# A change to a kernel

A Trainium2 kernel in raw Bass. Each change is traced through the code before it is run; then its result is given, and at the end why.

## The inputs

From the reference program:

~~~python
kernel_name = 'mk_prb_d1_jaxref_r8_8176f8'
_drawn_inputs = setup_inputs
def setup_inputs(seed: int=0):
    np.random.seed(seed)
    _w = jnp.asarray
    def _L0_attn_setup():
        import jax, jax.numpy as jnp
        import numpy as np
        B, S, D, H, DH = (4, 256, 128, 16, 64)
        SCALE = 1.0 / DH ** 0.5
        LN_EPS = 1e-05
        def _layer_norm(x, gamma, beta):
            mu = jnp.mean(x, axis=-1, keepdims=True)
            var = jnp.mean(jnp.square(x - mu), axis=-1, keepdims=True)
            return gamma * (x - mu) * jax.lax.rsqrt(var + LN_EPS) + beta
        key = jax.random.key(seed)
        ks = jax.random.split(key, 5)
        h = jax.random.normal(ks[0], (B, S, D), dtype=jnp.float32)
        Wq = SCALE * jax.random.normal(ks[1], (D, H * DH), dtype=jnp.float32)
        Wk = SCALE * jax.random.normal(ks[2], (D, H * DH), dtype=jnp.float32)
        Wv = SCALE * jax.random.normal(ks[3], (D, H * DH), dtype=jnp.float32)
        Wo = SCALE * jax.random.normal(ks[4], (H * DH, D), dtype=jnp.float32)
        gamma = jnp.ones((D,), dtype=jnp.float32)
        beta = jnp.zeros((D,), dtype=jnp.float32)
        return {'h': h, 'Wq': Wq, 'Wk': Wk, 'Wv': Wv, 'Wo': Wo, 'gamma': gamma, 'beta': beta}
    _L0_attn_in = _L0_attn_setup()
    def _L0_ffn_setup():
        import jax, jax.numpy as jnp
        import numpy as np
        D_MODEL, D_FF, N_EXPERTS, TOP_K = (128, 256, 8, 2)
        B, S = (2, 256)
        key = jax.random.key(seed)
        ks = jax.random.split(key, 6)
        sd = 1.0 / np.sqrt(D_MODEL)
        sf = 1.0 / np.sqrt(D_FF)
        return {'x': jax.random.normal(ks[0], (B, S, D_MODEL), jnp.float32), 'router_w': jax.random.normal(ks[1], (N_EXPERTS, D_MODEL), jnp.float32) * sd, 'gate_w': jax.random.normal(ks[2], (N_EXPERTS, D_MODEL, D_FF), jnp.float32) * sd, 'gate_b': jnp.zeros((N_EXPERTS, D_FF), jnp.float32), 'up_w': jax.random.normal(ks[3], (N_EXPERTS, D_MODEL, D_FF), jnp.float32) * sd, 'up_b': jnp.zeros((N_EXPERTS, D_FF), jnp.float32), 'down_w': jax.random.normal(ks[4], (N_EXPERTS, D_FF, D_MODEL), jnp.float32) * sf, 'down_b': jnp.zeros((N_EXPERTS, D_MODEL), jnp.float32)}
    _L0_ffn_in = _L0_ffn_setup()
    _d = {'L0_attn_h': _L0_attn_in['h'], 'L0_attn_Wq': _L0_attn_in['Wq'], 'L0_attn_Wk': _L0_attn_in['Wk'], 'L0_attn_Wv': _L0_attn_in['Wv'], 'L0_attn_Wo': _L0_attn_in['Wo'], 'L0_attn_gamma': _L0_attn_in['gamma'], 'L0_attn_beta': _L0_attn_in['beta'], 'L0_ffn_router_w': _L0_ffn_in['router_w'], 'L0_ffn_gate_w': _L0_ffn_in['gate_w'], 'L0_ffn_gate_b': _L0_ffn_in['gate_b'], 'L0_ffn_up_w': _L0_ffn_in['up_w'], 'L0_ffn_up_b': _L0_ffn_in['up_b'], 'L0_ffn_down_w': _L0_ffn_in['down_w'], 'L0_ffn_down_b': _L0_ffn_in['down_b']}
    _x0 = _d['L0_attn_h']
    _d['L0_attn_h'] = jax.random.normal(jax.random.fold_in(jax.random.key(seed), 1), (4, 512, 128), dtype=_x0.dtype)
    del _x0
    return _d
def setup_inputs(seed=0):
    import zlib
    import numpy as np
    out = dict(_drawn_inputs(seed))
    spreads = {'L0_attn_gamma': (1.0, 0.2),
     'L0_attn_beta': (0.0, 0.1),
     'L0_ffn_gate_b': (0.0, 0.339),
     'L0_ffn_up_b': (0.0, 0.336),
     'L0_ffn_down_b': (0.0, 0.1)}
    factors = {}
    for name, (base, spread) in spreads.items():
        noise = np.random.default_rng([zlib.crc32(name.encode()), seed]).standard_normal(out[name].shape)
        drawn = base * np.exp(spread * noise) if base else spread * noise
        out[name] = jnp.asarray(drawn.astype(out[name].dtype))
    for name, factor in factors.items():
        out[name] = (out[name] * factor).astype(out[name].dtype)
    return out
~~~

## The kernel

This version passes the check below. Parts that the changes do not touch are left out, as marked.

~~~python
from contextlib import ExitStack
import concourse.bass as bass
from concourse import mybir
ALU = mybir.AluOpType
ACT = mybir.ActivationFunctionType
AX = mybir.AxisListType
F32 = mybir.dt.float32
F32R = mybir.dt.float32r
P = 128
B, S, D = 4, 512, 128
T = B * S
NT = T // P
TB = S // P
DH = 64
NP = 8
E = 8
F = 256
NF = F // P
EPS = 1e-5
SCALE = DH ** -0.5
def layer_kernel(nc: bass.Bass, x, wq, wk, wv, wo, gamma, beta, router_w,
                 gate_w, gate_b, up_w, up_b, down_w, down_b, out):
    xr = x.rearrange("b (t p) d -> p (b t) d", p=P)
    outr = out.rearrange("b (t p) d -> p (b t) d", p=P)
    with ExitStack() as ctx:
        def sb(name, shape, dt=F32):
            return ctx.enter_context(nc.sbuf_tensor(name, shape, dt))
        def sem(name):
            return ctx.enter_context(nc.semaphore(name))
# ... lines 30 to 37 left out
        gb = sb("gb", [P, 2, D])
# ... lines 39 to 41 left out
        biast = sb("biast", [P, 2, E * NF])
# ... lines 43 to 50 left out
        grow = sb("grow", [1, 2, D])
        rw_hi = sb("rw_hi", [P, E], F32R)
        rw_lo = sb("rw_lo", [P, E], F32R)
        wqk_hi = sb("wqk_hi", [P, 2, NP * P], F32R)
        wqk_lo = sb("wqk_lo", [P, 2, NP * P], F32R)
        wv_hi = sb("wv_hi", [P, NP * P], F32R)
        wv_lo = sb("wv_lo", [P, NP * P], F32R)
        wo_sb = sb("wo_sb", [P, NP, D])
        v_now = sb("v_now", [P, TB, NP * P])
        k_hi = sb("k_hi", [P, 2, S], F32R)
        k_lo = sb("k_lo", [P, 2, S], F32R)
        q_hi = sb("q_hi", [P, 2, S], F32R)
        q_lo = sb("q_lo", [P, 2, S], F32R)
        shift = sb("shift", [P, 2, S], F32R)
        q_top = sb("q_top", [P, 2, P])
        probs = sb("probs", [P, 2, TB, 2, S])
        psums = sb("psums", [P, 3, 2, S])
        o_norm = sb("o_norm", [P, S])
        inv_den = sb("inv_den", [P, S])
# ... lines 70 to 81 left out
        wv_in = raw[:, 2 * NP * P:3 * NP * P]
        bias_rows, router_rows = rows[0:2 * E * NF, 0, :], rows[0:E, 1, :]
        psum = ctx.enter_context(nc.psum_tensor("psum", [P, 8, 512], F32))
        sc_bank, mx_bank = 0, 4
        v_bank = k_bank = 6
        q_bank = 7
        o_psum = psum[:, 6, :]
        den_psum = psum[:, 7, :]
        turned = psum[:, mx_bank, 0:P]
        turn_bank = 5
        rows_bank = 3
        gate_bank, down_bank, probt_bank = 0, 4, 6
        x_loaded = [sem(f"x_loaded{b}") for b in range(B)]
        wv_loaded = sem("wv_loaded")
        rows_loaded = sem("rows_loaded")
        wqk_loaded = sem("wqk_loaded")
# ... lines 98 to 112 left out
        xt_lo_ready = sem("xt_lo_ready")
        rows_turned = sem("rows_turned")
        rows_kept = sem("rows_kept")
        logits_ready = sem("logits_ready")
        logits_kept = sem("logits_kept")
        v_ready = sem("v_ready")
        v_kept = sem("v_kept")
# ... lines 120 to 127 left out
        qk_ready = sem("qk_ready")
        hi_ready = sem("hi_ready")
        lo_ready = sem("lo_ready")
# ... lines 131 to 133 left out
        shift_ready = sem("shift_ready")
        scores_ready = sem("scores_ready")
        probs_ready = sem("probs_ready")
# ... lines 137 to 139 left out
        o_copied = sem("o_copied")
# ... lines 141 to 143 left out
        inv_ready = sem("inv_ready")
        o_ready = sem("o_ready")
        wo_ready = sem("wo_ready")
        share_copied = sem("share_copied")
# ... lines 148 to 162 left out
        UNITS = NP * B
        LAST = UNITS - 1
        def slice_of(u):
            if u == 0:
                return None
            b, j = (u - 1) // NP, (u - 1) % NP
            if j < TB:
                return (TB * b + j, 1) if b else None
            return (TB * (b + 1) + j - TB, 0) if b + 1 < B else None
        def slices_before(u):
            return 2 * TB + sum(slice_of(i) is not None for i in range(u))
        def v_needed(u):
            b, pair = u // NP, u % NP
            return NP * b + (2 * TB if pair >= TB or b == 0 else TB)
        def share_bank(u):
            return 7 if u < LAST - 1 else 6
        block = ctx.enter_context(nc.Block())
        @block.tensor
        def _(pe):
            def turn(b, bank):
                for k in range(TB):
                    pe.wait_ge(xn_ready, TB * b + k + 1)
                    mm = pe.transpose(psum[:, bank, P * k:P * k + P], xn[:, TB * b + k, :], ident[:, :])
                mm.then_inc(xt_turned, 1)
            def turn_rows():
                pe.wait_ge(rows_loaded, 96)
                n = 2 * E * NF
                pe.transpose(psum[:, rows_bank, 0:n], bias_rows, ident[0:n, 0:n])
                pe.transpose(psum[:, rows_bank, 64:64 + E], router_rows, ident[0:E, 0:E])
                for a in range(2):
                    mm = pe.matmul(psum[:, rows_bank, 128 + D * a:128 + D * a + D], ones[0:1, :], grow[:, a, :],
                                   start=True, stop=True)
                mm.then_inc(rows_turned, 1)
            def project_v(t, half, bank):
                cols, tok = slice(512 * half, 512 * half + 512), slice(P * t, P * t + P)
                o = psum[:, bank, :]
                pe.matmul(o, xt_hi[:, tok], wv_hi[:, cols], start=True, stop=False)
                pe.matmul(o, xt_hi[:, tok], wv_lo[:, cols], start=False, stop=False)
                pe.matmul(o, xt_lo[:, tok], wv_hi[:, cols], start=False, stop=True).then_inc(v_ready, 1)
            def route_logits(b, bank):
                pe.wait_ge(xt_lo_ready, b + 1)
                for t in range(TB * b, TB * b + TB):
                    at = E * (t % TB)
                    o, tok = psum[:, bank, at:at + E], slice(P * t, P * t + P)
                    pe.matmul(o, xt_hi[:, tok], rw_hi[:, :], start=True, stop=False)
                    pe.matmul(o, xt_hi[:, tok], rw_lo[:, :], start=False, stop=False)
                    mm = pe.matmul(o, xt_lo[:, tok], rw_hi[:, :], start=False, stop=True)
                mm.then_inc(logits_ready, 1)
            def project(u):
                b, pair = u // NP, u % NP
                tok, cols = slice(S * b, S * b + S), slice(P * pair, P * pair + P)
                if pair == 0:
                    pe.wait_ge(xt_lo_ready, b + 1)
                if u == 0:
                    pe.wait_ge(w_split, 2)
                if u == 2:
                    pe.wait_ge(w_split_all, 1)
                for which, bank in ((1, k_bank), (0, q_bank)):
                    o = psum[:, bank, :]
                    if u >= 3:
                        pe.wait_ge(*((o_copied, u - 2) if which else (inv_ready, 2 * u - 5)))
                    elif u >= 1:
                        pe.wait_ge(lo_ready, 2 * u - which)
                    pe.matmul(o, wqk_hi[:, which, cols], xt_hi[:, tok], start=True, stop=False)
                    pe.matmul(o, wqk_lo[:, which, cols], xt_hi[:, tok], start=False, stop=False)
                    pe.matmul(o, wqk_hi[:, which, cols], xt_lo[:, tok], start=False, stop=True).then_inc(qk_ready, 1)
            def scores_for_max(u, qt):
                par = u % 2
                if qt == 0:
                    pe.wait_ge(hi_ready, 2 * u + 2)
                else:
                    pe.wait_ge(top_ready, 4 * u + qt)
                for h in range(2):
                    of = slice(DH * h, DH * h + DH)
                    mm = pe.matmul(psum[:, mx_bank + h, :], q_hi[of, par, P * qt:P * qt + P], k_hi[of, par, :],
                                   start=True, stop=True)
                mm.then_inc(top_scores, 1)
            def turn_max(u):
                pe.wait_ge(top_ready, 4 * u + 4)
                pe.transpose(turned, q_top[:, u % 2, :], ident[:, :]).then_inc(top_turned, 1)
            def scores(u, kt):
                par, keys = u % 2, slice(P * kt, P * kt + P)
                for n, (of_k, of_q) in enumerate(((k_hi, q_hi), (k_lo, q_hi), (k_hi, q_lo))):
                    for h in range(2):
                        of = slice(DH * h, DH * h + DH)
                        pe.matmul(psum[:, sc_bank + 2 * (kt % 2) + h, :], of_k[of, par, keys], of_q[of, par, :],
                                  start=(n == 0), stop=False)
            def scores_shift(u, kt):
                for h in range(2):
                    of = slice(DH * h, DH * h + DH)
                    mm = pe.matmul(psum[:, sc_bank + 2 * (kt % 2) + h, :], ones_r[of, :], shift[of, u % 2, :],
                                   start=False, stop=True)
                mm.then_inc(scores_ready, 1)
            def values(u, kt):
                pair, par = u % NP, u % 2
                for h in range(2):
                    at = P * pair + DH * h
                    mm = pe.matmul(o_psum[DH * h:DH * h + DH, :], v_now[:, kt, at:at + DH],
                                   probs[:, par, kt, h, :], start=(kt == 0), stop=(kt == TB - 1))
                if kt == TB - 1:
                    mm.then_inc(pv_done, 1)
            def denominators(u):
                pe.wait_ge(sums_ready, u + 1)
                if u >= 1:
                    pe.wait_ge(inv_ready, 2 * u)
                for h in range(2):
                    mm = pe.matmul(den_psum[DH * h:DH * h + DH, :], ones[:, 0:DH], psums[:, u % 2, h, :],
                                   start=True, stop=True)
                mm.then_inc(den_ready, 1)
            def last_denominators():
                pe.wait_ge(part_sums, 2 * LAST + 1)
                pe.wait_ge(inv_ready, 2 * LAST)
                for h in range(2):
                    parts = (psums[:, LAST % 2, h, :], probs[:, LAST % 2, 2, h, :], probs[:, LAST % 2, 3, h, :])
                    for i, part in enumerate(parts):
                        mm = pe.matmul(den_psum[DH * h:DH * h + DH, :], ones[:, 0:DH], part,
                                       start=(i == 0), stop=(i == len(parts) - 1))
                mm.then_inc(den_ready, 1)
            def output_share(u):
                pe.wait_ge(o_ready, u + 1)
                bank = share_bank(u)
                for t in range(TB):
                    mm = pe.matmul(psum[:, bank, P * t:P * t + P], o_norm[:, P * t:P * t + P],
                                   wo_sb[:, u % NP, :], start=True, stop=True)
                mm.then_inc(wo_ready, 1)
            def unit(u):
                more = u + 1 < UNITS
                pe.wait_ge(lo_ready, 2 * u + 2)
                pe.wait_ge(*((probs_ready, 4 * u - 1) if u else (v_kept, 2 * TB)))
                scores(u, 0)
                if u:
                    pe.wait_ge(probs_ready, 4 * u)
                scores(u, 1)
                pe.wait_ge(shift_ready, u + 1)
                scores_shift(u, 0)
                scores_shift(u, 1)
                if 3 <= u <= 5:
                    pe.wait_ge(xt_lo_ready, u - 1)
                if u == 0 or 6 <= u <= 8:
                    pe.wait_ge(logits_kept, u - 4 if u else 1)
                if more:
                    scores_for_max(u + 1, 0)
                    pe.wait_ge(lo_ready, 2 * u + 3)
                if slice_of(u):
                    project_v(*slice_of(u), v_bank)
                if more:
                    pe.wait_ge(lo_ready, 2 * u + 4)
                if u >= 2:
                    output_share(u - 2)
                if more:
                    scores_for_max(u + 1, 1)
                if u >= 1:
                    pe.wait_ge(v_kept, max(slices_before(u + 1), v_needed(u - 1)))
                    for kt in range(TB):
                        values(u - 1, kt)
                    if u >= 2:
                        pe.wait_ge(share_copied, u - 1)
                    denominators(u - 1)
                if more:
                    scores_for_max(u + 1, 2)
                pe.wait_ge(probs_ready, 4 * u + 1)
                scores(u, 2)
                scores_shift(u, 2)
                pe.wait_ge(probs_ready, 4 * u + 2)
                scores(u, 3)
                scores_shift(u, 3)
                if more:
                    scores_for_max(u + 1, 3)
                if u + 2 < UNITS:
                    project(u + 2)
                if more:
                    turn_max(u + 1)
                if 2 <= u <= 4:
                    turn(u - 1, turn_bank)
                if 5 <= u <= 7:
                    route_logits(u - 4, turn_bank)
            def turn_prob(b):
                if b:
                    pe.wait_ge(probt_kept, b)
                for k in range(TB):
                    mm = pe.transpose(psum[0:E, probt_bank, P * k:P * k + P], prob[:, TB * b + k, :], ident[:, :])
                mm.then_inc(probt_turned, 1)
            def routed_bias(b):
                pe.wait_ge(probt_kept, b + 1)
                if b:
                    pe.wait_ge(bias_kept, b)
                for k in range(TB):
                    mm = pe.matmul(psum[:, probt_bank + 1, P * k:P * k + P], probt[:, P * k:P * k + P],
                                   down_bias[:, :], start=True, stop=True)
                mm.then_inc(bias_ready, 1)
# ... lines 353 to 363 left out
            def down(e, par, blk, first):
                n = 4 * e + blk
                pe.wait_ge(hid_ready, 2 * n + 2)
                if not (first and blk < 2):
                    pe.wait_ge(y_added, 4 * n - 4)
                for t in range(TB):
                    for c in range(NF):
                        mm = pe.matmul(psum[:, down_bank + blk % 2, P * t:P * t + P],
                                       hid[blk % 2][:, c, P * t:P * t + P], wd[par][:, c, :],
                                       start=(c == 0), stop=(c == NF - 1))
                mm.then_inc(down_ready, 1)
            def expert(e, par, first):
                pe.wait_ge(w_parted, 2 * e + 2)
                for blk in range(B):
                    for c in range(NF):
                        gate_up(e, par, blk, c, first)
                    if blk:
                        down(e, par, blk - 1, first)
                    elif not first:
                        down(e - 1, 1 - par, B - 1, False)
            pe.wait_ge(const_made, 3)
            turn_rows()
            turn(0, turn_bank)
            project(0)
            for t in range(TB):
                scores_for_max(0, t)
                if t == 0:
                    pe.wait_ge(wv_split, 2)
                for half in range(2):
                    n = 2 * t + half
                    if n == rows_bank:
                        pe.wait_ge(rows_kept, 4)
                    if n >= 4:
                        pe.wait_ge(v_kept, n - 3)
                    project_v(t, half, n % 4)
            turn_max(0)
            project(1)
            route_logits(0, turn_bank)
            for u in range(UNITS):
                unit(u)
            pe.wait_ge(o_copied, LAST)
            pe.wait_ge(probs_ready, 4 * LAST + 4)
            for kt in range(TB):
                values(LAST, kt)
            last_denominators()
            pe.wait_ge(o_copied, LAST + 1)
            output_share(LAST - 1)
            pe.wait_ge(w_parted, 2)
            gate_up(0, 0, 0, 0, True)
            gate_up(0, 0, 0, 1, True)
            gate_up(0, 0, 1, 0, True)
            gate_up(0, 0, 1, 1, True)
            pe.wait_ge(share_copied, LAST)
            output_share(LAST)
            down(0, 0, 0, True)
            for blk in range(2, B):
# ... lines 420 to 423 left out
            pe.wait_ge(prob_ready, 1)
            pe.wait_ge(share_copied, LAST + 1)
            pe.wait_ge(inv_ready, 2 * LAST + 2)
            for blk in range(B):
                for c in range(NF):
# ... lines 429 to 437 left out
        def _(act):
            def inverse_root(g, n):
                act.wait_ge(var_ready, n)
                act.activation(small[:, 1, g], small[:, 0, g], ACT.Ln).then_inc(var_log, 1)
                act.wait_ge(var_log, 1 if n == 1 else 2)
                act.activation(small[:, 2, g], small[:, 1, g], ACT.Exp, scale=-0.5).then_inc(root_ready, 1)
            def round_wv(half):
                cols = slice(512 * half, 512 * half + 512)
                act.activation(wv_hi[:, cols], wv_in[:, cols], ACT.Copy).then_inc(wv_rounded, 1)
            def copy_xt(b, bank):
                act.wait_ge(xt_turned, b + 1)
                act.activation(xt_hi[:, S * b:S * b + S], psum[:, bank, :], ACT.Copy).then_inc(xt_hi_ready, 1)
            def keep_v(n, t, half, bank):
                act.wait_ge(v_ready, n + 1)
                act.activation(v_now[:, t % TB, 512 * half:512 * half + 512], psum[:, bank, :], ACT.Copy)\
                   .then_inc(v_kept, 1)
            def keep_logits(b, bank):
                act.wait_ge(logits_ready, b + 1)
                act.activation(prob[:, TB * b:TB * b + TB, :].rearrange("p t e -> p (t e)"),
                               psum[:, bank, 0:TB * E], ACT.Copy).then_inc(logits_kept, 1)
            def upper(u):
                par = u % 2
                act.wait_ge(qk_ready, 2 * u + 1)
                act.activation(k_hi[:, par, :], psum[:, k_bank, :], ACT.Copy).then_inc(hi_ready, 1)
                act.wait_ge(qk_ready, 2 * u + 2)
                act.activation(q_hi[:, par, :], psum[:, q_bank, :], ACT.Copy).then_inc(hi_ready, 1)
            def copy_output(u):
                act.wait_ge(pv_done, u + 1)
                act.activation(o_raw[:, u % 2, :], o_psum, ACT.Copy).then_inc(o_copied, 1)
            def guess_inverse(u):
                act.wait_ge(den_ready, u + 1)
                act.activation(guess[:, :], den_psum, ACT.Ln).then_inc(log_ready, 1)
                act.wait_ge(log_ready, u + 1)
                act.activation(guess[:, :], guess[:, :], ACT.Exp, scale=-1.0).then_inc(guess_ready, 1)
            def copy_share(u):
                act.wait_ge(wo_ready, u + 1)
                if u >= 1:
                    act.wait_ge(added, u)
                act.activation(share[:, :], psum[:, share_bank(u), :], ACT.Copy).then_inc(share_copied, 1)
            def exponent(u, kt):
                act.wait_ge(scores_ready, 4 * u + kt + 1)
                bank = sc_bank + 2 * (kt % 2)
                act.activation(probs[:, u % 2, kt, :, :], psum[:, bank:bank + 2, :], ACT.Exp, scale=SCALE)\
                   .then_inc(probs_ready, 1)
            def unit(u):
                if u >= 2:
                    act.wait_ge(sums_ready, u - 1)
                if u == LAST:
                    act.wait_ge(shifted, 1)
                    act.activation(prob[:, :, :], prob[:, :, :], ACT.Exp).then_inc(exp_ready, 1)
                if u == 1:
                    act.wait_ge(w_split_all, 1)
                exponent(u, 0)
                if slice_of(u):
                    keep_v(slices_before(u), *slice_of(u), v_bank)
                exponent(u, 1)
                if u >= 2:
                    copy_share(u - 2)
                if u >= 1:
                    copy_output(u - 1)
                    guess_inverse(u - 1)
                exponent(u, 2)
                exponent(u, 3)
                if u + 2 < UNITS:
                    upper(u + 2)
                if 2 <= u <= 4:
                    copy_xt(u - 1, turn_bank)
                if 5 <= u <= 7:
                    keep_logits(u - 4, turn_bank)
                if u == 1:
                    inverse_root(slice(TB, NT), 4)
            def gate(e, par, blk, c):
                step = 8 * e + 2 * blk + c
                act.wait_ge(gate_ready, step + 1)
                if not (isinstance(e, int) and e == 0 and blk == 0):
                    act.wait_ge(hid_ready, step - 1)
                act.activation(gated[c], psum[:, gate_bank + 2 * c, :], ACT.Silu,
                               bias=bias_now[:, par, 0, c:c + 1]).then_inc(silu_ready, 1)
            def expert(e, par):
                act.wait_ge(bias_set, e + 1)
                for blk in range(B):
                    for c in range(NF):
                        gate(e, par, blk, c)
            act.dma_start(wv_in, wv).then_inc(wv_loaded, 16)
            act.preload_act_table_set("natural_log_exp_and_others")
            inverse_root(slice(0, TB), 1)
            act.wait_ge(wv_loaded, 16)
            round_wv(0)
            round_wv(1)
            copy_xt(0, turn_bank)
            upper(0)
            act.wait_ge(wqk_loaded, 32)
            act.activation(wqk_hi[:, :, 2 * P:], wqk[:, :, 2 * P:], ACT.Copy).then_inc(wqk_rounded, 1)
            for n in range(2 * TB):
                keep_v(n, n // 2, n % 2, n % 4)
            upper(1)
            keep_logits(0, turn_bank)
            for u in range(UNITS):
                unit(u)
            copy_output(LAST)
            guess_inverse(LAST)
            copy_share(LAST - 1)
            act.wait_ge(bias_set, 1)
            for blk in range(B):
                for c in range(NF):
                    gate(0, 0, blk, c)
                if blk == 1:
                    copy_share(LAST)
            act.wait_ge(bias_set, 2)
            for blk in range(B):
# ... lines 548 to 550 left out
                if blk:
                    act.wait_ge(bias_ready, blk)
                act.activation(probt, psum[0:E, probt_bank, :], ACT.Copy).then_inc(probt_kept, 1)
                if blk == 2:
                    act.wait_ge(base_var, 1)
# ... lines 556 to 560 left out
        def _(dve):
# ... lines 562 to 587 left out
            def norm(b):
                for t in range(TB * b, TB * b + TB):
                    dve.scalar_tensor_tensor(out=xn[:, t, :], in0=rest[:, t, :], scalar=mv[:, t, 0:1],
                                             in1=small[:, 2, t:t + 1].to_broadcast([P, D]),
                                             op0=ALU.subtract, op1=ALU.mult).then_inc(xn_ready, 1)
            def lower_xt(b, bank):
                dve.wait_ge(xt_hi_ready, b + 1)
                dve.tensor_tensor(xt_lo[:, S * b:S * b + S], psum[:, bank, :],
                                  xt_hi[:, S * b:S * b + S].bitcast(F32), ALU.subtract).then_inc(xt_lo_ready, 1)
            def keep_rows():
                dve.wait_ge(rows_turned, 1)
                dve.tensor_copy(biast[:, :, :].rearrange("p a n -> p (a n)"), psum[:, rows_bank, 0:2 * E * NF])\
                   .then_inc(rows_kept, 1)
                dve.tensor_copy(rw_hi[:, :], psum[:, rows_bank, 64:64 + E]).then_inc(rows_kept, 1)
                dve.tensor_copy(gb[:, :, :].rearrange("p a n -> p (a n)"), psum[:, rows_bank, 128:128 + 2 * D])\
                   .then_inc(rows_kept, 1)
                dve.wait_ge(rows_kept, 3)
                dve.tensor_tensor(rw_lo[:, :], psum[:, rows_bank, 64:64 + E], rw_hi[:, :].bitcast(F32), ALU.subtract)\
                   .then_inc(rows_kept, 1)
            def route_shift():
                dve.wait_ge(logits_kept, B)
                dve.tensor_reduce(small[:, 4, :], prob[:, :, :], AX.X, ALU.max).then_inc(route_step, 1)
                dve.wait_ge(route_step, 1)
                top = small[:, 4, :].unsqueeze(2).to_broadcast([P, NT, E])
                dve.tensor_tensor(prob[:, :, :], prob[:, :, :], top, ALU.subtract).then_inc(shifted, 1)
            inv = small[:, 6, :].unsqueeze(2).to_broadcast([P, NT, E])
            def route_softmax():
                dve.wait_ge(exp_ready, 1)
                dve.tensor_reduce(small[:, 5, :], prob[:, :, :], AX.X, ALU.add).then_inc(route_step, 1)
                dve.wait_ge(route_step, 2)
                dve.reciprocal(small[:, 6, :], small[:, 5, :]).then_inc(route_step, 1)
                dve.wait_ge(route_step, 3)
                dve.tensor_tensor(prob[:, :, :], prob[:, :, :], inv, ALU.mult).then_inc(route_step, 1)
            def route_compare():
                dve.wait_ge(route_step, 4)
                for k in range(E):
                    for lo, hi, op in ((0, k + 1, ALU.is_gt), (k + 1, E, ALU.is_ge)):
                        if hi > lo:
                            other = prob[:, :, k:k + 1].to_broadcast([P, NT, hi - lo])
                            dve.tensor_tensor(above[:, :, lo:hi, k], other, prob[:, :, lo:hi], op)\
                               .then_inc(route_step, 1)
            compared = 4 + 2 * E - 1
            def route_rank():
                dve.wait_ge(route_step, compared)
                dve.tensor_reduce(rank, above, AX.X, ALU.add).then_inc(route_step, 1)
            def route_weights():
                dve.wait_ge(route_step, compared + 1)
                dve.scalar_tensor_tensor(out=prob[:, :, :], in0=rank, scalar=2.0, in1=prob[:, :, :],
                                         op0=ALU.is_lt, op1=ALU.mult).then_inc(route_step, 1)
                dve.wait_ge(route_step, compared + 2)
                dve.tensor_reduce(small[:, 5, :], prob[:, :, :], AX.X, ALU.add).then_inc(route_step, 1)
                dve.wait_ge(route_step, compared + 3)
                dve.tensor_scalar(small[:, 5, :], small[:, 5, :], 1e-9, None, ALU.add).then_inc(route_step, 1)
                dve.wait_ge(route_step, compared + 4)
                dve.reciprocal(small[:, 6, :], small[:, 5, :]).then_inc(route_step, 1)
                dve.wait_ge(route_step, compared + 5)
                dve.tensor_tensor(prob[:, :, :], prob[:, :, :], inv, ALU.mult).then_inc(prob_ready, 1)
            def add_routed_bias(b):
                dve.wait_ge(bias_ready, b + 1)
                dve.wait_ge(y_added, TB * b + TB)
                part = rest[:, TB * b:TB * b + TB, :].rearrange("p t d -> p (t d)")
                dve.tensor_tensor(part, psum[:, probt_bank + 1, :], part, ALU.add).then_inc(bias_kept, 1)
            def lower(u):
                par = u % 2
                dve.wait_ge(hi_ready, 2 * u + 1)
                dve.tensor_tensor(k_lo[:, par, :], psum[:, k_bank, :], k_hi[:, par, :].bitcast(F32), ALU.subtract)\
                   .then_inc(lo_ready, 1)
                dve.wait_ge(hi_ready, 2 * u + 2)
                dve.tensor_tensor(q_lo[:, par, :], psum[:, q_bank, :], q_hi[:, par, :].bitcast(F32), ALU.subtract)\
                   .then_inc(lo_ready, 1)
            def maximum(u, qt):
                dve.wait_ge(top_scores, 4 * u + qt + 1)
                tops = q_top[:, u % 2, :].rearrange("p (h t) -> p h t", h=2)
                dve.tensor_reduce(tops[:, :, qt], psum[:, mx_bank:mx_bank + 2, :], AX.X, ALU.max).then_inc(top_ready, 1)
            def set_shift(u):
                dve.wait_ge(top_turned, u + 1)
                dve.tensor_tensor(shift[:, u % 2, :].rearrange("p (t q) -> p t q", t=TB),
                                  turned.unsqueeze(1).to_broadcast([P, TB, P]),
                                  pick[:, :].unsqueeze(2).to_broadcast([P, TB, P]), ALU.mult).then_inc(shift_ready, 1)
            def invert(u):
                dve.wait_ge(guess_ready, u + 1)
                if u >= 1:
                    dve.wait_ge(o_ready, u)
                dve.tensor_tensor(inv_den[:, :], den_psum, guess[:, :], ALU.mult).then_inc(inv_ready, 1)
            def invert_more(u):
                dve.wait_ge(inv_ready, 2 * u + 1)
                dve.scalar_tensor_tensor(out=inv_den[:, :], in0=inv_den[:, :], scalar=2.0, in1=guess[:, :],
                                         op0=ALU.subtract, op1=ALU.mult).then_inc(inv_ready, 1)
            def unit(u):
                more = u + 1 < UNITS
                if u == LAST:
                    route_shift()
                    route_softmax()
                    route_compare()
                if more:
                    maximum(u + 1, 0)
                    maximum(u + 1, 1)
                if u == 0:
                    variances(1)
                    variances(2)
                if u == 1:
                    variances(3)
                if u == 2:
                    roots(slice(TB, NT), 2)
                if 2 <= u <= 4:
                    norm(u - 1)
                if more:
                    maximum(u + 1, 2)
                if u >= 1:
                    invert(u - 1)
                if u == LAST:
                    route_rank()
                    route_weights()
                if more:
                    maximum(u + 1, 3)
                if u >= 1:
                    invert_more(u - 1)
                if more:
                    set_shift(u + 1)
                if u + 2 < UNITS:
                    lower(u + 2)
                if 2 <= u <= 4:
                    lower_xt(u - 1, turn_bank)
            def set_bias(e, par):
                if not isinstance(e, int) or e:
                    dve.wait_ge(silu_ready, 8 * e)
                dve.tensor_scalar(bias_now[:, par, :, :], biast[:, :, bass.ds(NF * e, NF)], 0.0, None, ALU.add)\
                   .then_inc(bias_set, 1)
                dve.wait_ge(bias_set, e + 1)
# ... lines 717 to 757 left out
            variances(0)
            roots(slice(0, TB), 1)
            norm(0)
            dve.wait_ge(wqk_loaded, 32)
            dve.tensor_copy(wqk_hi[:, :, 0:2 * P], wqk[:, :, 0:2 * P]).then_inc(w_split, 1)
            dve.wait_ge(w_split, 1)
            dve.tensor_tensor(wqk_lo[:, :, 0:2 * P], wqk[:, :, 0:2 * P], wqk_hi[:, :, 0:2 * P].bitcast(F32),
                              ALU.subtract).then_inc(w_split, 1)
            keep_rows()
            lower_xt(0, turn_bank)
            lower(0)
            dve.wait_ge(pick_made, 2)
            for t in range(TB):
                maximum(0, t)
            set_shift(0)
            lower(1)
            for u in range(UNITS):
                unit(u)
            dve.wait_ge(prob_ready, 1)
            set_bias(0, 0)
            invert(LAST)
            invert_more(LAST)
            done = 0
            for blk in range(B):
                for c in range(NF):
                    multiply(0, 0, blk, c)
                if blk:
# ... lines 785 to 809 left out
        def _(pool):
            def normalise(u):
                pool.wait_ge(o_copied, u + 1)
                pool.wait_ge(inv_ready, 2 * u + 2)
                if u >= 1:
                    pool.wait_ge(wo_ready, u)
                pool.tensor_tensor(o_norm[:, :], o_raw[:, u % 2, :], inv_den[:, :], ALU.mult).then_inc(o_ready, 1)
            def add_share(u):
                b = u // NP
                pool.wait_ge(share_copied, u + 1)
                if u >= 1:
                    pool.wait_ge(added, u)
                total = xn[:, TB * b:TB * b + TB, :].rearrange("p t d -> p (t d)")
                pool.tensor_tensor(total, total, share[:, :], ALU.subtract).then_inc(added, 1)
            def first_sums(u):
                par = u % 2
                pool.wait_ge(probs_ready, 4 * u + 2)
                if u >= 2:
                    pool.wait_ge(den_ready, u - 1)
                pool.tensor_tensor(psums[:, par, :, :], probs[:, par, 0, :, :], probs[:, par, 1, :, :], ALU.add)\
                    .then_inc(part_sums, 1)
            def other_sums(u):
                par = u % 2
                pool.wait_ge(probs_ready, 4 * u + 4)
                if u >= 1:
                    pool.wait_ge(sums_ready, u)
                pool.tensor_tensor(psums[:, 2, :, :], probs[:, par, 2, :, :], probs[:, par, 3, :, :], ALU.add)\
                    .then_inc(part_sums, 1)
                pool.wait_ge(part_sums, 2 * u + 2)
                pool.tensor_tensor(psums[:, par, :, :], psums[:, par, :, :], psums[:, 2, :, :], ALU.add)\
                    .then_inc(sums_ready, 1)
            def unit(u):
                if u >= 2:
                    normalise(u - 2)
                if u >= 1:
                    other_sums(u - 1)
                first_sums(u)
                if u >= 2:
                    add_share(u - 2)
            def split(twice, par, first):
                e = 2 * twice + par
                pool.wait_ge(w_loaded[par], 48 * twice + 48)
                if not first:
                    pool.wait_ge(gate_ready, 8 * e - 8)
                pool.tensor_tensor(w_hi[par], w_in[par], ones[:, 0:1].unsqueeze(2).to_broadcast([P, 2, F]), ALU.mult)\
                    .then_inc(w_parted, 1)
                pool.wait_ge(w_parted, 2 * e + 1)
                pool.tensor_tensor(w_lo[par], w_in[par], w_hi[par].bitcast(F32), ALU.subtract).then_inc(w_parted, 1)
# ... lines 858 to 869 left out
            for half in range(2):
                cols = slice(512 * half, 512 * half + 512)
                pool.wait_ge(wv_rounded, half + 1)
                pool.tensor_tensor(wv_lo[:, cols], wv_in[:, cols], wv_hi[:, cols].bitcast(F32), ALU.subtract)\
                    .then_inc(wv_split, 1)
            pool.wait_ge(wqk_rounded, 1)
            pool.tensor_tensor(wqk_lo[:, :, 2 * P:], wqk[:, :, 2 * P:], wqk_hi[:, :, 2 * P:].bitcast(F32), ALU.subtract)\
                .then_inc(w_split_all, 1)
            split(0, 0, True)
            for u in range(UNITS):
                unit(u)
            normalise(LAST - 1)
            add_share(LAST - 1)
            normalise(LAST)
            add_share(LAST)
            split(0, 1, True)
            with pool.Fori(1, E // 2) as twice:
                for par in range(2):
                    split(twice, par, False)
            pool.wait_ge(base_step, 2 * NT + 5)
            for n, (by, op) in enumerate(((mv2[:, :, 0:1], ALU.subtract), (small[:, 2, :].unsqueeze(2), ALU.mult),
                                          (gb[:, 0:1, :], ALU.mult), (gb[:, 1:2, :], ALU.add))):
                if n:
                    pool.wait_ge(normed, n)
# ... lines 894 to 896 left out
            def load_expert(e, par):
                sp.dma_start(w_in[par][:, 0, :], gate_w[bass.ds(e, 1), :, :].rearrange("e d f -> d (e f)"))\
                  .then_inc(w_loaded[par], 16)
                sp.dma_start(w_in[par][:, 1, :], up_w[bass.ds(e, 1), :, :].rearrange("e d f -> d (e f)"))\
                  .then_inc(w_loaded[par], 16)
                sp.dma_start(wd[par], down_w[bass.ds(e, 1), :, :].rearrange("e (c p) d -> p (e c) d", p=P))\
                  .then_inc(w_loaded[par], 16)
# ... lines 904 to 942 left out
_INS = ['L0_attn_h', 'L0_attn_Wq', 'L0_attn_Wk', 'L0_attn_Wv', 'L0_attn_Wo', 'L0_attn_gamma', 'L0_attn_beta',
        'L0_ffn_router_w', 'L0_ffn_gate_w', 'L0_ffn_gate_b', 'L0_ffn_up_w', 'L0_ffn_up_b', 'L0_ffn_down_w',
        'L0_ffn_down_b']
_OUTS = [((4, 512, 128), 'float32')]
def kernel(**inputs):
# ... lines 948 to 953 left out
    for name in _INS:
        a = _np.ascontiguousarray(inputs[name])
        arrays[f"in_{name}_dram"] = a
        args.append(nc.dram_tensor(f"in_{name}_dram", a.shape, _mybir.dt.from_np(a.dtype), kind="ExternalInput").ap())
    for i, (shape, dtype) in enumerate(_OUTS):
        dt = _mybir.dt.from_np(_np.dtype(dtype))
        args.append(nc.dram_tensor(f"out_{i}_dram", shape, dt, kind="ExternalOutput").ap())
# ... lines 961 to 965 left out
~~~

## The check

Each version is built for the chip and then run in the instruction-level simulator with its race detector on. The run must end, and the outputs must be finite and agree with the reference within bounds. A version can fail by a data race, a semaphore race, a deadlock, NaN or inf, wrong values, a read of memory that it has not written, or a refusal by the build. The simulator fills memory that was never written with NaN and refuses most reads of bytes that still belong to an earlier tile.

## Change 1, to the kernel above

~~~diff
--- before.py
+++ after.py
@@ -87,8 +87,8 @@
         q_bank = 7
         o_psum = psum[:, 6, :]
         den_psum = psum[:, 7, :]
-        turned = psum[:, mx_bank, 0:P]
-        turn_bank = 5
+        turned = psum[:, 3, 0:P]
+        turn_bank = 2
         rows_bank = 3
         gate_bank, down_bank, probt_bank = 0, 4, 6
         x_loaded = [sem(f"x_loaded{b}") for b in range(B)]
@@ -219,10 +219,14 @@
                     pe.wait_ge(w_split_all, 1)
                 for which, bank in ((1, k_bank), (0, q_bank)):
                     o = psum[:, bank, :]
-                    if u >= 3:
-                        pe.wait_ge(*((o_copied, u - 2) if which else (inv_ready, 2 * u - 5)))
-                    elif u >= 1:
+                    if u == 1 or u == 2 or u == 3 and not which:
                         pe.wait_ge(lo_ready, 2 * u - which)
+                    elif u and which and slice_of(u - 2):
+                        pe.wait_ge(v_kept, slices_before(u - 1))
+                    elif u and which:
+                        pe.wait_ge(o_copied, u - 2)
+                    elif u:
+                        pe.wait_ge(share_copied, u - 3)
                     pe.matmul(o, wqk_hi[:, which, cols], xt_hi[:, tok], start=True, stop=False)
                     pe.matmul(o, wqk_lo[:, which, cols], xt_hi[:, tok], start=False, stop=False)
                     pe.matmul(o, wqk_hi[:, which, cols], xt_lo[:, tok], start=False, stop=True).then_inc(qk_ready, 1)
@@ -288,36 +292,29 @@
             def unit(u):
                 more = u + 1 < UNITS
                 pe.wait_ge(lo_ready, 2 * u + 2)
-                pe.wait_ge(*((probs_ready, 4 * u - 1) if u else (v_kept, 2 * TB)))
+                pe.wait_ge(*((probs_ready, 4 * u) if u else (v_kept, 2 * TB)))
+                if u == 0:
+                    pe.wait_ge(logits_kept, 1)
+                if more:
+                    scores_for_max(u + 1, 0)
                 scores(u, 0)
-                if u:
-                    pe.wait_ge(probs_ready, 4 * u)
+                pe.wait_ge(shift_ready, u + 1)
+                if 3 <= u <= 5:
+                    pe.wait_ge(xt_lo_ready, u - 1)
+                if 6 <= u <= 8:
+                    pe.wait_ge(logits_kept, u - 4)
                 scores(u, 1)
-                pe.wait_ge(shift_ready, u + 1)
                 scores_shift(u, 0)
                 scores_shift(u, 1)
-                if 3 <= u <= 5:
-                    pe.wait_ge(xt_lo_ready, u - 1)
-                if u == 0 or 6 <= u <= 8:
-                    pe.wait_ge(logits_kept, u - 4 if u else 1)
                 if more:
-                    scores_for_max(u + 1, 0)
-                    pe.wait_ge(lo_ready, 2 * u + 3)
+                    scores_for_max(u + 1, 1)
                 if slice_of(u):
+                    pe.wait_ge(o_copied, u)
                     project_v(*slice_of(u), v_bank)
-                if more:
-                    pe.wait_ge(lo_ready, 2 * u + 4)
                 if u >= 2:
                     output_share(u - 2)
-                if more:
-                    scores_for_max(u + 1, 1)
-                if u >= 1:
-                    pe.wait_ge(v_kept, max(slices_before(u + 1), v_needed(u - 1)))
-                    for kt in range(TB):
-                        values(u - 1, kt)
-                    if u >= 2:
-                        pe.wait_ge(share_copied, u - 1)
-                    denominators(u - 1)
+                if u + 2 < UNITS:
+                    project(u + 2)
                 if more:
                     scores_for_max(u + 1, 2)
                 pe.wait_ge(probs_ready, 4 * u + 1)
@@ -328,8 +325,23 @@
                 scores_shift(u, 3)
                 if more:
                     scores_for_max(u + 1, 3)
+                pe.wait_ge(v_kept, v_needed(u))
                 if u + 2 < UNITS:
-                    project(u + 2)
+                    pe.wait_ge(lo_ready, 2 * u + 5)
+                elif u:
+                    pe.wait_ge(o_copied, u)
+                values(u, 0)
+                if u >= 1:
+                    if u + 2 < UNITS:
+                        pe.wait_ge(lo_ready, 2 * u + 6)
+                    else:
+                        pe.wait_ge(share_copied, u - 1)
+                    denominators(u - 1)
+                values(u, 1)
+                pe.wait_ge(probs_ready, 4 * u + 3)
+                values(u, 2)
+                pe.wait_ge(probs_ready, 4 * u + 4)
+                values(u, 3)
                 if more:
                     turn_max(u + 1)
                 if 2 <= u <= 4:
@@ -382,9 +394,9 @@
                     elif not first:
                         down(e - 1, 1 - par, B - 1, False)
             pe.wait_ge(const_made, 3)
-            turn_rows()
             turn(0, turn_bank)
             project(0)
+            turn_rows()
             for t in range(TB):
                 scores_for_max(0, t)
                 if t == 0:
@@ -396,15 +408,12 @@
                     if n >= 4:
                         pe.wait_ge(v_kept, n - 3)
                     project_v(t, half, n % 4)
+            pe.wait_ge(v_kept, 2 * TB)
             turn_max(0)
             project(1)
             route_logits(0, turn_bank)
             for u in range(UNITS):
                 unit(u)
-            pe.wait_ge(o_copied, LAST)
-            pe.wait_ge(probs_ready, 4 * LAST + 4)
-            for kt in range(TB):
-                values(LAST, kt)
             last_denominators()
             pe.wait_ge(o_copied, LAST + 1)
             output_share(LAST - 1)
@@ -444,6 +453,13 @@
             def round_wv(half):
                 cols = slice(512 * half, 512 * half + 512)
                 act.activation(wv_hi[:, cols], wv_in[:, cols], ACT.Copy).then_inc(wv_rounded, 1)
+            def keep_rows():
+                act.wait_ge(rows_turned, 1)
+                act.activation(rw_hi[:, :], psum[:, rows_bank, 64:64 + E], ACT.Copy).then_inc(rows_kept, 1)
+                act.activation(biast[:, :, :].rearrange("p a n -> p (a n)"), psum[:, rows_bank, 0:2 * E * NF], ACT.Copy)\
+                   .then_inc(rows_kept, 1)
+                act.activation(gb[:, :, :].rearrange("p a n -> p (a n)"), psum[:, rows_bank, 128:128 + 2 * D], ACT.Copy)\
+                   .then_inc(rows_kept, 1)
             def copy_xt(b, bank):
                 act.wait_ge(xt_turned, b + 1)
                 act.activation(xt_hi[:, S * b:S * b + S], psum[:, bank, :], ACT.Copy).then_inc(xt_hi_ready, 1)
@@ -490,16 +506,16 @@
                 exponent(u, 0)
                 if slice_of(u):
                     keep_v(slices_before(u), *slice_of(u), v_bank)
-                exponent(u, 1)
                 if u >= 2:
                     copy_share(u - 2)
-                if u >= 1:
-                    copy_output(u - 1)
-                    guess_inverse(u - 1)
+                exponent(u, 1)
+                if u + 2 < UNITS:
+                    upper(u + 2)
                 exponent(u, 2)
                 exponent(u, 3)
-                if u + 2 < UNITS:
-                    upper(u + 2)
+                if u >= 1:
+                    guess_inverse(u - 1)
+                copy_output(u)
                 if 2 <= u <= 4:
                     copy_xt(u - 1, turn_bank)
                 if 5 <= u <= 7:
@@ -526,6 +542,7 @@
             round_wv(1)
             copy_xt(0, turn_bank)
             upper(0)
+            keep_rows()
             act.wait_ge(wqk_loaded, 32)
             act.activation(wqk_hi[:, :, 2 * P:], wqk[:, :, 2 * P:], ACT.Copy).then_inc(wqk_rounded, 1)
             for n in range(2 * TB):
@@ -534,7 +551,6 @@
             keep_logits(0, turn_bank)
             for u in range(UNITS):
                 unit(u)
-            copy_output(LAST)
             guess_inverse(LAST)
             copy_share(LAST - 1)
             act.wait_ge(bias_set, 1)
@@ -594,13 +610,7 @@
                 dve.wait_ge(xt_hi_ready, b + 1)
                 dve.tensor_tensor(xt_lo[:, S * b:S * b + S], psum[:, bank, :],
                                   xt_hi[:, S * b:S * b + S].bitcast(F32), ALU.subtract).then_inc(xt_lo_ready, 1)
-            def keep_rows():
-                dve.wait_ge(rows_turned, 1)
-                dve.tensor_copy(biast[:, :, :].rearrange("p a n -> p (a n)"), psum[:, rows_bank, 0:2 * E * NF])\
-                   .then_inc(rows_kept, 1)
-                dve.tensor_copy(rw_hi[:, :], psum[:, rows_bank, 64:64 + E]).then_inc(rows_kept, 1)
-                dve.tensor_copy(gb[:, :, :].rearrange("p a n -> p (a n)"), psum[:, rows_bank, 128:128 + 2 * D])\
-                   .then_inc(rows_kept, 1)
+            def lower_router():
                 dve.wait_ge(rows_kept, 3)
                 dve.tensor_tensor(rw_lo[:, :], psum[:, rows_bank, 64:64 + E], rw_hi[:, :].bitcast(F32), ALU.subtract)\
                    .then_inc(rows_kept, 1)
@@ -693,19 +703,18 @@
                     norm(u - 1)
                 if more:
                     maximum(u + 1, 2)
+                if u + 2 < UNITS:
+                    lower(u + 2)
+                if more:
+                    maximum(u + 1, 3)
                 if u >= 1:
                     invert(u - 1)
+                    invert_more(u - 1)
                 if u == LAST:
                     route_rank()
                     route_weights()
                 if more:
-                    maximum(u + 1, 3)
-                if u >= 1:
-                    invert_more(u - 1)
-                if more:
                     set_shift(u + 1)
-                if u + 2 < UNITS:
-                    lower(u + 2)
                 if 2 <= u <= 4:
                     lower_xt(u - 1, turn_bank)
             def set_bias(e, par):
@@ -763,12 +772,13 @@
             dve.wait_ge(w_split, 1)
             dve.tensor_tensor(wqk_lo[:, :, 0:2 * P], wqk[:, :, 0:2 * P], wqk_hi[:, :, 0:2 * P].bitcast(F32),
                               ALU.subtract).then_inc(w_split, 1)
-            keep_rows()
             lower_xt(0, turn_bank)
             lower(0)
             dve.wait_ge(pick_made, 2)
             for t in range(TB):
                 maximum(0, t)
+                if t == 0:
+                    lower_router()
             set_shift(0)
             lower(1)
             for u in range(UNITS):
@@ -840,12 +850,12 @@
                     .then_inc(sums_ready, 1)
             def unit(u):
                 if u >= 2:
-                    normalise(u - 2)
+                    add_share(u - 2)
+                first_sums(u)
+                if u < LAST:
+                    other_sums(u)
                 if u >= 1:
-                    other_sums(u - 1)
-                first_sums(u)
-                if u >= 2:
-                    add_share(u - 2)
+                    normalise(u - 1)
             def split(twice, par, first):
                 e = 2 * twice + par
                 pool.wait_ge(w_loaded[par], 48 * twice + 48)
@@ -878,7 +888,6 @@
             split(0, 0, True)
             for u in range(UNITS):
                 unit(u)
-            normalise(LAST - 1)
             add_share(LAST - 1)
             normalise(LAST)
             add_share(LAST)
~~~

### Trace

**Step 1. The hunks in order.**
1. `turned` moves from bank 4 to bank 3, and `turn_bank` from 5 to 2.
2. `project(u)` gets new waits on `lo_ready`, `v_kept`, `o_copied`, `share_copied` for banks 6 and 7.
3. PE `unit(u)`: `scores_for_max(u + 1, 0)` comes first; `project(u + 2)` moves ahead of `scores(u, 2)`; `values(u)` replaces `values(u - 1)`; `denominators(u - 1)` sits between `values`.
4. PE prologue: `turn_rows()` goes after `project(0)`, and a `v_kept` wait precedes `turn_max(0)`. The tail `values(LAST, kt)` is removed.
5. ACT: a new `keep_rows` evacuates bank 3. In `unit`, `copy_share`, `upper(u + 2)`, `guess_inverse(u - 1)` and `copy_output(u)` are reordered.
6. DVE: `lower_router` replaces `keep_rows`. `lower(u + 2)` moves between maxima 2 and 3; `invert` and `invert_more` become adjacent.
7. Pool: `add_share`, `first_sums`, `other_sums(u)`, `normalise(u - 1)` are reordered.

**Step 2. Prologue banks.** Does `project_v` with n = 2 overwrite bank 2 while `copy_xt(0)` or `lower_xt(0)` still reads `turn(0)`? `project(0)` has waited `xt_lo_ready` 1, and that subtraction itself waited `xt_hi_ready` 1, so both readers are finished.

Bank 3 holds the rows. ACT makes `rows_kept` 1 to 3, DVE waits for 3 and makes 4, and PE waits for 4 at n = 3. DVE reaches `lower_router` after `maximum(0, 0)`, which needs only `scores_for_max(0, 0)`, issued earlier on PE. No cycle arises. The ACT copies read PSUM and write SBUF, which is legal. `rw_lo` is written before `rows_kept` 4. `set_bias` reads `biast` on DVE after its wait for 3.

**Step 3. Banks 2 and 3 in the loop.** `turn_max(u + 1)` writes bank 3, which held `scores(u, 3)`. PE has waited `probs_ready, 4 * u + 4` before `values(u, 3)`, so the exponent has read it. In the next unit, `shift_ready, u + 1` stands before `scores(u, 1)`, which reuses bank 3.

For bank 2, `turn(1)` is issued at the end of unit 2, and unit 3 waits `xt_lo_ready` 2 before `scores(3, 1)`. `route_logits(1)` ends unit 5, and unit 6 waits `logits_kept` 2. Unit 0 waits `logits_kept` 1. These waits cover every reuse.

**Step 4. Bank 6.** At u = 5, `slice_of(5)` is (4, 0). `project_v` waits `o_copied` 5, so `copy_output(4)` has read the bank. `project(7)` waits `v_kept, slices_before(6)`, which is 9, and slice 5 is the ninth. `values(5, 0)` waits `lo_ready` 15, after k of unit 7 was lowered. At u = 1 no slice exists, and `project(3)` waits `o_copied` 1, that is `copy_output(0)`. At u = 31 `elif u` waits `o_copied` 31. Each owner of bank 6 is followed by a wait on its reader.

**Step 5. Bank 7.** In unit 2, `output_share(0)` waits `o_ready` 1; `normalise(0)` needed `inv_ready` 2, so the denominators were read. `project(4)` for q waits `share_copied` 1. `denominators(1)` waits `lo_ready` 10, which is q of unit 4. In unit 1, `project(3)` waits `lo_ready` 6. Bank 7 has a consistent chain.

**Step 6. Counts on Pool.** `first_sums(u)` makes `part_sums` 2u + 1 and `other_sums(u)` makes 2u + 2, as its wait expects. For LAST the second is skipped, so `last_denominators` sees 2·LAST + 1. `add_share(u - 2)` needs `copy_share(u - 2)`, which ACT issues after `exponent(u, 0)`. Nothing there depends on Pool's `first_sums(u)`. These counts agree.

**Step 7. The operand buffers behind the moved projection.** `k_hi`, `k_lo`, `q_hi` and `q_lo` are `[P, 2, S]`, indexed by `u % 2`. Thus `upper(u + 2)` writes exactly the slot that `scores(u, kt)` reads. Is it still held back until unit u's scores are finished?

`upper` waits only `qk_ready, 2 * u + 1` and `2 * u + 2`. Before the change, `project(u + 2)` stood after `scores(u, 3)` on PE. The skill's tensor engine page says matmuls complete in program order, so `qk_ready` implied that all reads of the slot were finished. After the change PE issues:

`project(u + 2)`, `scores_for_max(u + 1, 2)`, then `pe.wait_ge(probs_ready, 4 * u + 1)`, `scores(u, 2)`, and later `scores(u, 3)`.

So `qk_ready` now says nothing about `scores(u, 2)` and `scores(u, 3)`.

**Step 8. The first trip by hand.** Unit 0: `project(2)` increments `qk_ready` to 5 and 6. ACT runs `exponent(0, 0)`, `exponent(0, 1)`, then `upper(2)`: `k_hi[:, 0, :]` after `qk_ready` 5 and `q_hi[:, 0, :]` after 6. PE's `scores(0, 2)` reads `k_hi[of, 0, 256:384]` and `q_hi[of, 0, :]` after `probs_ready` 1 only; `scores(0, 3)` follows `probs_ready` 2 only.

Could an ACT wait order the write after the reads? Between `exponent(0, 1)` and `upper(2)` there is none. `scores_ready` 3, which would show `scores(0, 2)` finished, is awaited only by `exponent(0, 2)`, after `upper(2)`. Could the reads instead be ordered after the write? `probs_ready` 2 comes from `exponent(0, 1)`, before `upper(2)`. Neither direction is ordered.

DVE repeats it: `lower(2)` writes `k_lo[:, 0, :]` and `q_lo[:, 0, :]` after `hi_ready` 5 and 6. Its preceding `maximum(1, 2)` needs `scores_for_max(1, 2)`, which PE also issues before `scores(0, 2)`. The overlap exists in every unit with u + 2 < 32.

**Step 9. Remaining places.** `v_now`: `keep_v` in unit 5 overwrites half 0 after `values(3)`, which PE finished in unit 3, and `v_ready` carries that order. `values(8)` waits `v_kept` 12, met by slices 5 to 8. The `probs` slot is reused only after `scores_ready` of unit u + 2, later on PE than `values(u)`, and after `sums_ready`. No cycle appears among PE, ACT, DVE and Pool: each wait in unit u points to work of unit u issued earlier or of unit u - 1.

**Step 10. Weighing.** The bank rotations close, and no hang was found. The two-slot key and query buffers lost the ordering that program order gave them. From unit 0 on, ACT and DVE overwrite the slots that PE still has to read for key tiles 2 and 3. Mixed operands would also spoil the values, but the unordered accesses come first, so the race detector should report SBUF accesses to `k_hi`, `q_hi` or their low parts.

Verdict before the run: it fails with a data race (chance of passing: 3 in 100).

### Result

The version failed with a data race.

~~~text
RaceCondition: Single-core race (core 0)
READ(k_hi) without proper synchronization with prior op WRITE(k_hi) which is Activation instruction #26, but this READ is only synchronized with Activation instructions through #24.
Prior Instruction I-3490 : ACT Activation wait:S[qk_ready]>=5 out=[dt.float32r@k_hi_set:[[1024, 128], [1, 512]]] in=[dt.float32@psum_set+3072:[[4096, 128], [1, 512]], 0, 1, 0] func=ActivationFunctionType.Copy  update:S[hi_ready]++1
Current Instruction I-179 :  PE Matmult wait:S[probs_ready]>=1 out=[dt.float32@psum_set:[[4096, 128], [1, 512]]] in=[dt.float32r@q_hi_set:[[1024, 64], [1, 512]], dt.float32r@k_hi_set+256:[[1024, 64], [1, 128]]] start_tensor_calc=True stop_tensor_calc=False tile_size=(64, 128) tile_position=(0, 0) 
~~~

## Trying a fix

Step 8 found it: `upper(2)` is the Activation write of `k_hi` (#26, `qk_ready` >= 5), and `scores(0, 2)` is the Matmult at `k_hi` offset 256 (`probs_ready` >= 1, synchronized through #24). The repair must hold `upper(u + 2)` until `scores_ready` reaches `4 * u + 4`.

~~~diff
--- before.py
+++ after.py
@@ -511,4 +511,5 @@
                 exponent(u, 1)
                 if u + 2 < UNITS:
+                    act.wait_ge(scores_ready, 4 * u + 4)
                     upper(u + 2)
                 exponent(u, 2)
~~~

The count `4 * u + 4` proves that PE finished all four key tiles, so `upper` may overwrite its slot; `lower` inherits the order through `hi_ready`. PE reaches that count with `probs_ready` `4 * u + 2`, already supplied by `exponent(u, 1)`, so no cycle arises. The early projection stays. The remaining risk is a second fault that the first hid, such as an alias in left-out lines touched by the moved `turn_rows` or `copy_output`. Chance of passing: 85 in 100.

The patched version passed the check.

The run confirms that the patched version passes the check; it was not run on a chip. The patch cures the fault: the added wait is the order that two slots need, and `lower` inherits it. It gives up the overlap of `upper(u + 2)` with `scores(u, 2)` and `scores(u, 3)`, and `exponent(u, 2)` queues behind both. "must hold" is too strong: `project(u + 2)` after `scores(u, 3)` would order the write through `qk_ready`.

## Why change 1 failed

Two slots chosen by `u % 2` need the writer of unit u + 2 ordered after the last read for unit u. Before the change `project(u + 2)` followed `scores(u, 3)` on PE; the Trainium skill's tensor engine page says that matmuls complete in program order, so `qk_ready` proved those reads finished. The values could be wrong on a chip too (not run): the overview page calls unsynced concurrent access a real hazard, and the scores could mix units 0 and 2.

The trace in hindsight. The verdict before the run was right, for the right cause. Steps 7 and 8 decided it: the lost issue order, then unit 0 by hand.

Step 9 has a false sentence: "each wait in unit u points to work of unit u issued earlier or of unit u - 1". `v_needed(5)` is 8, met by the prologue's `keep_v`, and `route_logits(1)` in unit 5 waits `xt_lo_ready` 2, made by `lower_xt(1)` in unit 2. These older waits do no harm.

The bank, `v_kept` and `lo_ready` numbers of steps 3 to 5 recount correctly. The patched version's pass agrees with steps 2 to 6 under the simulator. The race on `k_lo` and `q_lo` follows from the code but was not reported; the patch covers it, since `lower(u + 2)` waits `hi_ready` from the delayed `upper(u + 2)`.

To carry over. When a change moves a producer ahead of remaining readers on an in-order engine, recheck each double-buffered slot whose overwrite was held back only by that producer's semaphore: the count may no longer imply that the old slot's reads are finished.
